# Macaron transformer block: half-step feed-forward, masked attention, second half-step feed-forward

A Trainium2 kernel in raw Bass, and a series of changes to it. Each change is traced through the code, then its result is given.

The kernel keeps the activations `x` in SBUF and runs a first feed-forward stage, an attention stage and a second feed-forward stage. Each stage gives every engine its own instruction stream inside a block, and only semaphores order one engine against another. `ffn_stage` walks chunks of 512 tokens: VectorE normalises into `xn`, TensorE transposes into `xt_ps`, ScalarE and VectorE split the result into `x_hi` and `x_lo`, and the products end in `y_ps`. `attention_plan` fixes the order of the attention events and which of the shared PSUM banks they use; query and key rows pass through `q_dram` and `k_dram`. The hooks `early` and `late` place the start and the end of the attention work inside the two feed-forward stages, on the same engines.

## The inputs

The reference program's inputs, by name, type and shape:

~~~text
L0_attn_x: float32 [8, 1024, 256]
L0_attn_wq: float32 [256, 48]
L0_attn_wk: float32 [256, 48]
L0_attn_wv: float32 [256, 256]
L0_attn_wo: float32 [256, 256]
L0_attn_head_dirs: float32 [16, 3]
L0_attn_scale: float32 [1]
L0_ffn_w_gate: int32 [768, 256]
L0_ffn_w_up: int32 [768, 256]
L0_ffn_w_down: int32 [256, 768]
~~~

## The kernel

This version passes the check below. Parts that the changes do not touch are left out, as marked.

~~~python
import math
from contextlib import ExitStack
import concourse.bass as bass
from concourse import mybir
F32 = mybir.dt.float32
F32R = mybir.dt.float32r
BF16 = mybir.dt.bfloat16
I32 = mybir.dt.int32
ALU = mybir.AluOpType
ACT = mybir.ActivationFunctionType
AX_X = mybir.AxisListType.X
P = 128
CHUNK = 512
TPC = CHUNK // P
EPS = 1e-5
W_SCALE = 1.0 / 127.0
EXACT_MAX = 2048.0
MASKED = -1.0e30
SBUF_BASE = 16512
KEPT = 6528
LATE_INVERSE, LATE_PRODUCTS, LATE_OUTPUTS, LATE_ADDS = (0, 4), ((0, 2), (1, 0)), ((0, 4), (1, 1)), ((0, 5), (1, 2))
class Buffers:
    pass
class Layout:
    def __init__(self, nc, offset):
        self.nc, self.offset = nc, offset
    def skip(self, size):
        self.offset += size
        return self.offset - size
    def sb(self, name, shape, dt):
        size = math.prod(shape[1:]) * (2 if dt == BF16 else 4)
        at = self.skip((size + 31) // 32 * 32)
        return self.nc.alloc_sbuf_tensor_at(name, shape, dt, offset=at)
def ffn_buffers(nc, ctx, g, tag, lay, x_hi, x_lo, xn, w_lo, h_hi, h_lo):
    f = Buffers()
# ... lines 36 to 43 left out
    def sem(name):
        return ctx.enter_context(nc.semaphore(f"{tag}_{name}"))
# ... lines 46 to 56 left out
def ffn_stage(nc, ctx, g, f, w_gate, w_up, w_down, x_in, x_out, hooks):
    C = w_gate.shape[0]
    HID = w_gate.shape[1]
    KC = C // P
    MH = HID // P
    T = g.x.shape[1]
    NCH = T // TPC
    OUT_SCALE = 0.5 * W_SCALE * W_SCALE
# ... lines 65 to 67 left out
    NW = KC * HID
# ... lines 69 to 74 left out
    x_loaded, stats_done, mv_done, vareps_done, rstd_done = (
        f.x_loaded, f.stats_done, f.mv_done, f.vareps_done, f.rstd_done)
    xn_done, xt_done, xhi_done, xlo_done = f.xn_done, f.xt_done, f.xhi_done, f.xlo_done
    gate_done, up_done, act_done, h_done = f.gate_done, f.up_done, f.act_done, f.h_done
    hhi_done, hlo_done, y_done, x_done, x_stored = f.hhi_done, f.hlo_done, f.y_done, f.x_done, f.x_stored
    max_done, above_done, sum_done = f.max_done, f.above_done, f.sum_done
    parts = [slice(n * NW, (n + 1) * NW) for n in range(3)]
    def view(w, n):
        k = KC if n < 2 else MH
        return w[:, n * NW:(n + 1) * NW].rearrange("p (k n) -> p k n", k=k)
    def tiles(c):
        return x[:, c * TPC:(c + 1) * TPC, :]
    def half(c, n):
        return x[:, c * TPC + 2 * n:c * TPC + 2 * n + 2, :]
    def tile(c, i):
        return x[:, c * TPC + i, :]
    def wait(eng, semaphore, value):
        if value > 0:
            eng.wait_ge(semaphore, value)
    block = ctx.enter_context(nc.Block())
    @block.sync
    def _(sp):
        def load_weight(n):
            w = (w_gate, w_up, w_down)[n]
            sp.dma_start(w_ints[:, parts[n]].rearrange("p (k n) -> p k n", k=w.shape[0] // P),
                         w.rearrange("(k p) n -> p k n", p=P)).then_inc(int_loaded[n], 16)
        if first_ffn:
            for c in range(NCH):
                wait(sp, x_loaded[c % 2], c // 2 * 16)
                sp.dma_start(tiles(c), x_in[:, c * TPC:(c + 1) * TPC, :]).then_inc(x_loaded[c % 2], 16)
                if c == 0:
                    for n in range(3):
                        load_weight(n)
        else:
            for n in range(3):
                load_weight(n)
        hooks.sync(sp)
        if x_out is not None:
            for c in range(NCH):
                sp.wait_ge(x_done, (c + 1) * 2)
                sp.dma_start(x_out[:, c * TPC:(c + 1) * TPC, :], tiles(c)).then_inc(x_stored[c % 2], 16)
            for p in range(2):
                sp.wait_ge(x_stored[p], NCH // 2 * 16)
    @block.gpsimd
    def _(pool):
        hook = hooks.gpsimd(pool)
        def rstd_of(c):
            pool.wait_ge(mv_done, c + 1 - made)
            nc.gpsimd.tensor_tensor(var_eps[:, :], mv[:, :, 1], g.eps[:, 0:TPC], ALU.add).then_inc(vareps_done, 1)
            pool.wait_ge(vareps_done, c + 1 - made)
            nc.gpsimd.tensor_tensor(rstd[:, :], var_eps[:, :], g.neg_half[:, 0:TPC],
                                    ALU.pow).then_inc(rstd_done, 1)
        def step(c):
            if c + 1 < NCH:
                rstd_of(c + 1)
            for m in range(MH):
                n = c * MH + m
                pool.wait_ge(h_done, n + 1)
                pool.wait_ge(hhi_done, n + 1)
                wait(pool, y_done, (c - 1) * 2)
                nc.gpsimd.tensor_tensor(h_lo[c % 2][:, m, :], h_sb[:, m % 3, :], h_hi[c % 2][:, m, :],
                                        ALU.subtract).then_inc(hlo_done, 1)
                hook(c, m)
        if first_ffn:
            pool.wait_ge(g.consts_done, g.N_CONSTS)
            rstd_of(0)
        pool.wait_ge(g.flag_done, 1)
        has_low = pool.value_load(g.flag[0:1, 0:1], min_val=0, max_val=1 << 30)
        with pool.If(has_low > 0):
            for n in range(3):
                if first_ffn:
                    pool.wait_ge(hi_done, n + 1)
                    source = w_f32
                else:
                    pool.wait_ge(int_loaded[n], 16)
                    nc.gpsimd.tensor_copy(f.w_loaded[:, parts[n]], w_ints[:, parts[n]]).then_inc(f32_done, 1)
                    pool.wait_ge(f32_done, n + 1)
                    source = f.w_loaded
                nc.gpsimd.tensor_tensor(w_lo[:, parts[n]], source[:, parts[n]], w_hi[:, parts[n]],
                                        ALU.subtract).then_inc(lo_done, 1)
        for c in range(NCH):
            step(c)
        hook(NCH, 0)
    @block.scalar
    def _(act):
        hook = hooks.scalar(act)
        def split_x(c):
            for kc in range(KC):
                act.wait_ge(xt_done, (c - made) * KC + kc + 1)
                nc.scalar.copy(x_hi[c % 2][:, kc, :], xt_ps[:, kc, :]).then_inc(xhi_done, 1)
        def step(c):
# ... lines 166 to 182 left out
        def f32_weight(n):
            act.wait_ge(int_loaded[n], 16)
            nc.scalar.copy(w_f32[:, parts[n]], w_ints[:, parts[n]]).then_inc(f32_done, 1)
        def high_weight(n):
            act.wait_ge(f32_done, n + 1)
            nc.scalar.copy(w_hi[:, parts[n]], w_f32[:, parts[n]]).then_inc(hi_done, 1)
        if first_ffn:
            f32_weight(0)
# ... lines 191 to 200 left out
    def _(dve):
        hook = hooks.vector(dve)
        def ln_stats(c):
            if first_ffn:
                dve.wait_ge(x_loaded[c % 2], c // 2 * 16 + 16)
            for i in range(TPC):
                last = nc.vector.bn_stats(stats[:, i, :], tile(c, i))
            last.then_inc(stats_done, 1)
        def ln_gather():
            for i in range(TPC):
                last = nc.vector.bn_aggr(mv[:, i, :], stats[:, i, :])
            last.then_inc(mv_done, 1)
        def ln_norm(c):
            dve.wait_ge(rstd_done, c + 1 - made)
            wait(dve, xt_done, (c - made) * KC)
            for i in range(TPC):
                last = nc.vector.tensor_scalar(xn[:, i, :], tile(c, i), mv[:, i, 0:1], rstd[:, i:i + 1],
                                               ALU.subtract, ALU.mult)
            last.then_inc(xn_done, 1)
        def split_x(c):
            for kc in range(KC):
                dve.wait_ge(xhi_done, (c - made) * KC + kc + 1)
                nc.vector.tensor_tensor(x_lo[c % 2][:, kc, :], xt_ps[:, kc, :], x_hi[c % 2][:, kc, :],
                                        ALU.subtract).then_inc(xlo_done, 1)
        def residual(c, n):
            dve.wait_ge(y_done, c * 2 + n + 1)
            nc.vector.scalar_tensor_tensor(out=half(c, n), in0=y_ps[:, n, :, :], scalar=OUT_SCALE,
                                           in1=half(c, n), op0=ALU.mult, op1=ALU.add).then_inc(x_done, 1)
        def step(c):
            def up(m):
                n = c * MH + m
                dve.wait_ge(act_done, n + 1)
                dve.wait_ge(up_done, n + 1)
# ... lines 234 to 272 left out
    def _(pe):
        hook = hooks.tensor(pe)
        def transpose_x(c):
            pe.wait_ge(xn_done, c + 1 - made)
            wait(pe, xlo_done, c * KC)
            hooks.free_xt(pe, c)
            for kc in range(KC):
                for i in range(TPC):
                    last = nc.tensor.transpose(xt_ps[:, kc, i * P:(i + 1) * P],
                                               xn[:, i, kc * P:(kc + 1) * P], g.ident[:, :])
                last.then_inc(xt_done, 1)
        def products(n, m, moving_hi, moving_lo, exact):
            for kc in range(KC):
# ... lines 286 to 291 left out
        def stage(exact):
            def down(c, i):
                if i == 0:
                    pe.wait_ge(hlo_done, (c + 1) * MH)
                    hooks.free_y(pe, c)
                if i % 2 == 0:
# ... lines 298 to 311 left out
            def step(c):
                pe.wait_ge(xlo_done, (c + 1) * KC)
                if c == 0 and not exact:
                    pe.wait_ge(lo_done, 3)
# ... lines 316 to 350 left out
HPG = 4
ROWS = 32
HD3 = 3
PARTS = 3
PROBS = 4
BANKS = 7
ROW_MAX = HD3 * PARTS * PARTS
ROW_ALL = ROW_MAX + PARTS
SIDE = {"MT": (230, "act", 477), "XT": (440, "act", 477), "QK": (860, "dve", 400), "V": (860, "act", 260),
        "WO": (860, "dve", 340)}
def columns(pieces):
    return sum(n for _, _, n, _ in pieces)
SEQ_PARTS = 4
class Clocks:
    SWITCH, READ, FREE = 97.0, 300.0, 110.0
    QUEUE = {"SAVE": (1900.0, 2000.0), "LK": (450.0, 2700.0), "LQ": (400.0, 2200.0), "NM": (2850.0, 1400.0),
             "OW": (500.0, 2200.0), "OR": (660.0, 2200.0), "SR": (500.0, 3000.0), "IW": (500.0, 1200.0),
             "IR": (700.0, 4000.0)}
    SMALL = (0.0, 598.25, 74.53, 368.65, -286.80)
    HUNGRY, WAITED, SINGLE, LAG, IN_MODE, TURN = 1.91, 1.84, 206.64, 3703.07, -261.99, 164.23
    def __init__(self):
        self.free = {"pe": 0.0, "act": 0.0, "dve": 0.0, "pool": 0.0, "sp": 0.0}
        self.bank = [0.0] * BANKS
        self.done = {}
        self.later = []
        self.mode = None
    def move(self, kind, ready):
        busy, landing = self.QUEUE[kind]
        self.free["sp"] = max(self.free["sp"], ready) + busy
# ... lines 380 to 383 left out
    def switch(self, mode):
        return self.SWITCH if self.mode not in (None, mode) else 0.0
# ... lines 386 to 390 left out
    def banks_at(self, k):
        return sorted(self.bank)[k - 1] + self.FREE if k else 0.0
# ... lines 393 to 396 left out
def attention_plan(NT, NG):
# ... lines 398 to 411 left out
    NE, NM = len(exp_units), len(max_units)
    def group(n):
        return n // NG, n % NG
# ... lines 415 to 425 left out
    def seen(*key):
        return done.get(key, 0.0)
    def unit_of(e):
        return exp_units[e[3]] if e[0] == "S" else max_units[e[3]]
# ... lines 430 to 455 left out
    def after(t, *e):
        c.later.append((t, e))
# ... lines 458 to 667 left out
    turn = iter(range(1 << 30))
    def lines(events):
        return [(e, tuple(next(turn) % BANKS for _ in users(e))) for e in events]
    def users(e):
        return e[2] if e[0] == "B" else (e,) if e[0] in SIDE else ()
    def bursts(half):
        return [("B", 1, tuple(("max", 1, 0, u, j, u * HPG + j) for j in range(HPG)))
                for u in (range(first_half) if half == 0 else range(first_half, NM))]
    early_work = {(2, 0): [("FOLD", 1)],
                  (14, 1): [("STAT", 1, 0), ("AGGR", 1, 0)], (14, 4): [("NORM", 1, 0)],
                  (14, 5): [("STAT", 1, 1), ("AGGR", 1, 1)],
                  (15, 0): [("XT", 1, 0, 0), ("XT", 1, 0, 1)],
                  (15, 1): [("NORM", 1, 1), ("QK", 1, 0), ("QK", 1, 1), ("V", 1, 0), ("V", 1, 1)],
                  (15, 2): [("V", 1, 2), ("V", 1, 3), ("XT", 1, 1, 0), ("XT", 1, 1, 1)],
                  (15, 3): [("QK", 1, 2), ("QK", 1, 3)]}
    values = [("V", 1, n) for n in range(per, NT)]
    first, others = bursts(0), bursts(1)
    prologue = [("CLEAR", 1), ("LK", 1, 0), ("LQ", 1, 0, 0), ("LQ", 1, 0, 1), ("LQ", 1, 1, 0)]
    prologue += [("LK", 1, g) for g in range(1, NG - 1)]
    prologue += first[:2] + values[:2] + first[2:] + values[2:] + [("MM", 1, 0, 0), ("MT", 1, 0, 0), ("NM", 1, 0, 0)]
    prologue += [("VA", 1, g) for g in range(NG - 1)] + others + [("MM", 1, 0, 1)]
    epilogue = [(e[0], 0, *e[2:]) for e, _ in body if e[0] != "B" and e[1] < 0]
    last_value = [e for e in epilogue if e[0] == "PV"]
    ending = [(e, (), ()) for e in epilogue if e[0] not in ("PV", "WO")]
# ... lines 692 to 701 left out
    def final(e):
        return e[1] <= 0 or (e[0] in ("STAT", "AGGR", "NORM", "XT") and e[2] == 0)
# ... lines 704 to 729 left out
def Attention(nc, ctx, g_, ffn1, ffn2, between, kept, large, wq, wk, wv, wo, head_dirs, scale, B):
    x = g_.x
    C = wv.shape[0]
    KC = C // P
    H = head_dirs.shape[0]
    HD = C // H
    NG = H // HPG
    T = x.shape[1]
    NT = T // B
    SEQ = NT * P
    NTC = SEQ // CHUNK
    QKW = H * HD3
    K0 = 64
    QT = 2 * P
    exp_units, early, max_units, first_half, sections, beginning, ending = attention_plan(NT, NG)
    NE, NC, NM = len(exp_units), len(exp_units) * HPG, len(max_units) * HPG
    NMH, first_max = len(max_units), first_half * HPG
    def sem(name):
        return ctx.enter_context(nc.semaphore(f"at_{name}"))
    def keep(name, shape, dt):
        return kept.sb(f"at_{name}", shape, dt)
    w_qk = keep("w_qk", [P, KC, P], F32)
# ... lines 752 to 793 left out
    with ExitStack() as psum:
        banks = psum.enter_context(nc.psum_tensor("at_banks", [P, BANKS, CHUNK], F32))
        o_ps = psum.enter_context(nc.psum_tensor("at_o_ps", [P, CHUNK], F32))
    q_dram = nc.dram_tensor("q_rows_dram", [B, H, ROWS, SEQ], BF16).ap()
    k_dram = nc.dram_tensor("k_rows_dram", [B, H, ROWS, SEQ], BF16).ap()
# ... lines 799 to 802 left out
    o_dram = nc.dram_tensor("o_rows_dram", [B, NTC, NG, HPG, ROWS, CHUNK], F32).ap()
    inv_dram = nc.dram_tensor("inv_sum_dram", [B, NTC, H, CHUNK], F32).ap()
# ... lines 805 to 827 left out
    SAVES = PARTS * PARTS * 16
    LOADS = HPG * 16
    NQ, NX = SEQ // QT, 2 * KC
    GE, GC, GM = NG * NE, NG * NC, NG * NM
# ... lines 832 to 843 left out
    KINDS = {"sync": ("SAVE", "LK", "LQ", "NM", "OW", "OR", "SR", "IW", "IR"),
# ... lines 845 to 864 left out
    def begin(where, kinds, emit):
        emit_all([x for at_chunk, x in beginning if at_chunk == where], kinds, emit, -1, lambda per, c: c - per)
    def end(kinds, emit):
        emit_all(ending, kinds, emit, B - 1, lambda per, c: (B - 1) * per + c)
    pool_waits, dve_waits, sp_waits = sem("pool_waits"), sem("dve_waits"), sem("sp_waits")
    def wait(eng, semaphore, value, passed=None):
        if not (isinstance(value, int) and value <= 0):
            w = eng.wait_ge(semaphore, value)
            if passed is not None:
                w.then_inc(passed, 1)
    def xn_of(b):
        return ffn1.xn if b < 0 else xn
    def repeated(mask, n):
        return mask[:, :].rearrange("p (o n) -> p o n", o=1).broadcast_to([P, n, P])
    def calls(db, g, u, j=0):
        return (db * NG + g) * NC + u * HPG + j
    def sync_emit(sp):
        def emit(e, used, held, b, at):
            kind, db = e[0], e[1]
            if kind == "SAVE":
                wait(sp, qk_first, at(NQ, (db + 1) * NQ), sp_waits)
                wait(sp, qk_third, at(NQ, (db + 1) * NQ), sp_waits)
                of_k, n = divmod(e[2], PARTS)
                for m in range(PARTS):
                    r = (m * PARTS + n if of_k else n * PARTS + m) * HD3
                    rows = (k_dram if of_k else q_dram)[bass.ds(b + db, 1), :, r:r + HD3, :]
                    sp.dma_start(rows.rearrange("o h d t -> (o h) d t"),
                                 qk_parts[K0 * of_k:K0 * of_k + QKW, n, :]).then_inc(k_saved if of_k else q_saved, 16)
            elif kind == "LK":
                g = e[2]
                wait(sp, k_saved, at(SAVES, (db + 1) * SAVES), sp_waits)
                wait(sp, pv_done, at(GE, ((db - 1) * NG + g + 1) * NE), sp_waits)
                rows = k_dram[bass.ds(b + db, 1), g * HPG:(g + 1) * HPG, :, :].rearrange("o h r t -> (o h r) t")
                sp.dma_start(k_rows[:, g, :], rows).then_inc(k_loaded[g], 16)
            elif kind == "LQ":
                _, _, g, c = e
                s = slice(c * CHUNK, (c + 1) * CHUNK)
                wait(sp, q_saved, at(SAVES, (db + 1) * SAVES), sp_waits)
                wait(sp, pv_done, at(GE, (db * NG + g - 2) * NE + (early if c == 0 else NE)), sp_waits)
                rows = q_dram[bass.ds(b + db, 1), g * HPG:(g + 1) * HPG, :, s].rearrange("o h r t -> (o h r) t")
                sp.dma_start(q_rows[:, g % 2, s], rows).then_inc(q_loaded[g % 2][c], 16)
            elif kind == "OW":
                _, _, g, c = e
                wait(sp, o_done, at(NG * 2, (db * NG + g) * 2 + c + 1), sp_waits)
                rows = o_dram[b + db, c, g, :, :, :].rearrange("j r t -> (j r) t")
                sp.dma_start(rows, o_t[:, g, c * CHUNK:(c + 1) * CHUNK]).then_inc(o_written[c][g // KC], 16)
            elif kind == "SR":
                c = e[2]
                for k in range(KC):
                    wait(sp, o_written[c][k], at(KC * 16, (db + 1) * KC * 16), sp_waits)
                rows = o_dram[b + db, c, :, :, HD, :].rearrange("g j (a t) -> (g j) a t", t=H * CHUNK // P)
                sp.dma_start(sums[:, c, :], rows).then_inc(sums_loaded[c], 16)
            elif kind == "IW":
                c = e[2]
                wait(sp, inv_done, at(NTC, db * NTC + c + 1), sp_waits)
                rows = inv_dram[b + db, c, :, :].rearrange("h (a t) -> (h a) t", t=H * CHUNK // P)
                sp.dma_start(rows, inv_sum[:, c, :]).then_inc(inv_written[c], 16)
            elif kind in ("OR", "IR"):
                _, _, c, k = e
                s = slice(c * CHUNK, (c + 1) * CHUNK)
                if kind == "OR":
                    wait(sp, o_written[c][k], at(KC * 16, (db + 1) * KC * 16), sp_waits)
                    wait(sp, wo_ready, at(NT, (db - 1) * NT + (c + 1) * TPC), sp_waits)
                    rows = o_dram[b + db, c, k * KC:(k + 1) * KC, :, 0:HD, :].rearrange("g j d t -> (g j) d t")
                    sp.dma_start(o_c[:, k, s], rows).then_inc(oc_loaded[c][k], 16)
                else:
                    wait(sp, inv_written[c], at(16, (db + 1) * 16), sp_waits)
                    wait(sp, on_done, at(NTC * KC, (db * NTC + c - 1) * KC + k + 1), sp_waits)
                    rows = inv_dram[b + db, c, k * P // HD:(k + 1) * P // HD, :].rearrange("h (o t) -> h o t", o=1)
                    sp.dma_start(inv_b[:, k, :], rows.broadcast_to([P // HD, HD, CHUNK])).then_inc(inv_loaded[c][k], 16)
            else:
                _, _, g, c = e
                wait(sp, max_t_done, at(NG * NTC, (db * NG + g) * NTC + c + 1), sp_waits)
                for j in range(HPG):
                    r = slice(ROWS * j + ROW_MAX, ROWS * j + ROW_ALL)
                    sp.dma_start(q_rows[r, g % 2, c * CHUNK:(c + 1) * CHUNK],
                                 max_t[r, c, :]).then_inc(maxima_loaded[c], 16)
        return emit
    def gpsimd_emit(pool):
        def emit(e, used, held, b, at):
            kind, db = e[0], e[1]
            if kind == "AGGR":
                n = db * 2 + e[2]
                wait(pool, mv_done, at(2, n + 1))
                nc.gpsimd.tensor_tensor(var_eps[:, :], mv[:, :, 1], g_.eps[:, 0:TPC],
                                        ALU.add).then_inc(vareps_done, 1)
                wait(pool, vareps_done, at(2, n + 1))
                nc.gpsimd.tensor_tensor(rstd[:, :], var_eps[:, :], g_.neg_half[:, 0:TPC],
                                        ALU.pow).then_inc(rstd_done, 1)
            elif kind == "CLEAR":
                nc.gpsimd.memset(max_parts[:], 0.0).then_inc(max_parts_cleared, 1)
                nc.gpsimd.memset(v_aug[:], 1.0).then_inc(v_cleared, 1)
                pool.wait_ge(max_parts_cleared, 1)
                pool.wait_ge(v_cleared, 1)
            elif kind == "QK":
                n = db * NQ + e[2]
                s = slice(e[2] * QT, (e[2] + 1) * QT)
                wait(pool, qk_rest_done, at(NQ, n + 1), pool_waits)
                wait(pool, q_saved, at(SAVES, db * SAVES))
                wait(pool, k_saved, at(SAVES, db * SAVES), pool_waits)
                nc.gpsimd.tensor_copy(qk_parts[:, 1, s], qk_rest[:, e[2] % 2, :]).then_inc(qk_second, 1)
                wait(pool, qk_second, at(NQ, n + 1))
                nc.gpsimd.tensor_tensor(qk_parts[:, 2, s], qk_rest[:, e[2] % 2, :], qk_parts[:, 1, s],
                                        ALU.subtract).then_inc(qk_third, 1)
            elif kind == "MM":
                _, _, g, c = e
                n = (db * NG + g) * NTC + c
                rows = max_parts[:, :, :].rearrange("p i (j r) -> p i j r", r=ROWS)
                parts = [rows[:, :, :, ROW_MAX + k] for k in range(PARTS)]
                rest = max_rest[:, c, :, :]
                m = maxima[:, c * TPC:(c + 1) * TPC, :]
                if c == 0:
                    wait(pool, max_done, at(GM, (db * NG + g) * NM + first_max), pool_waits)
                else:
                    m = maxima_all[:, :, :]
                    wait(pool, max_both, at(NG, db * NG + g + 1), pool_waits)
                wait(pool, mt_ready, at(NG * NTC, n), pool_waits)
                nc.gpsimd.tensor_copy(parts[0], m).then_inc(max_first, 1)
                wait(pool, max_first, at(NG * NTC, n + 1))
                nc.gpsimd.tensor_tensor(rest, m, parts[0], ALU.subtract).then_inc(max_rest_done, 1)
                wait(pool, max_rest_done, at(NG * NTC, n + 1), pool_waits)
                nc.gpsimd.tensor_copy(parts[1], rest).then_inc(max_second, 1)
                wait(pool, max_second, at(NG * NTC, n + 1))
                nc.gpsimd.tensor_tensor(parts[2], rest, parts[1], ALU.subtract).then_inc(max_parts_done, 1)
            elif kind == "ON":
                _, _, c, k = e
                s = slice(c * CHUNK, (c + 1) * CHUNK)
                wait(pool, oc_loaded[c][k], at(16, (db + 1) * 16), pool_waits)
                wait(pool, inv_loaded[c][k], at(16, (db + 1) * 16), pool_waits)
                nc.gpsimd.tensor_tensor(o_c[:, k, s], o_c[:, k, s], inv_b[:, k, :], ALU.mult).then_inc(on_done, 1)
            elif kind == "VA":
                g = e[2]
                wait(pool, v_copied, at(NT, (db + 1) * NT))
                wait(pool, pv_done, at(GE, ((db - 1) * NG + g + 1) * NE), pool_waits)
                hs = slice(g * HPG, (g + 1) * HPG)
                nc.gpsimd.tensor_copy(
                    v_aug[:, :, hs, 0:HD],
                    v_sb[:, :, g * HPG * HD:(g + 1) * HPG * HD].rearrange("p i (h d) -> p i h d", d=HD),
                ).then_inc(v_placed, 1)
        return emit
    def scalar_emit(act):
        def emit(e, used, held, b, at):
            kind, db = e[0], e[1]
            if kind == "S":
                _, _, g, u, j, turn = e
                n = columns(exp_units[u][1])
                if turn % HPG == 0:
                    wait(act, pv_done, at(GE, (db * NG + g) * NE + u + 1 - PROBS))
                wait(act, st_ready[j], at(GE, (db * NG + g) * NE + u + 1))
                nc.scalar.activation(probs[:, (g * NE + u) % PROBS, j, 0:n], banks[:, used[0], 0:n],
                                     ACT.Exp).then_inc(exp_done, 1)
            elif kind == "O":
                _, _, g, tc = e
                wait(act, pv_done, at(GE, (db * NG + g) * NE + (early if tc == 0 else NE)))
                wait(act, o_written[tc][g // KC], at(KC * 16, db * KC * 16))
                nc.scalar.copy(o_t[:, g, tc * CHUNK:(tc + 1) * CHUNK], o_ps[:, :]).then_inc(o_done, 1)
            elif kind == "XT":
                _, _, h, kc = e
                wait(act, xt_ready, at(NX, db * NX + h * KC + kc + 1))
                wait(act, v_ready, at(NT, db * NT + h * TPC))
                wait(act, qk_ready, at(NQ, db * NQ + h * NQ // 2))
                if b < 0:
                    act.wait_ge(rows_set, 2 * 16)
                if b + db == B:
                    act.wait_ge(q_saved, B * SAVES)
                    act.wait_ge(k_saved, B * SAVES)
                    nc.scalar.copy(ffn2.x_hi[0][:, kc, :], banks[:, used[0], :]).then_inc(xt_copied, 1)
                else:
                    nc.scalar.copy(xn_t[:, kc, :], banks[:, used[0], :]).then_inc(xt_copied, 1)
            elif kind == "QK":
                t = e[2]
                wait(act, qk_ready, at(NQ, db * NQ + t + 1))
                wait(act, q_saved, at(SAVES, db * SAVES))
                wait(act, k_saved, at(SAVES, db * SAVES))
                nc.scalar.copy(qk_parts[:, 0, t * QT:(t + 1) * QT], banks[:, used[0], 0:QT]).then_inc(qk_first, 1)
            elif kind == "MT":
                _, _, g, c = e
                n = (db * NG + g) * NTC + c
                wait(act, mt_ready, at(NG * NTC, n + 1))
                wait(act, maxima_loaded[c], at(NG * LOADS, (db * NG + g) * LOADS))
                nc.scalar.copy(max_t[:, c, :], banks[:, used[0], :]).then_inc(max_t_done, 1)
            else:
                i = e[2]
                wait(act, v_ready, at(NT, db * NT + i + 1))
                wait(act, v_placed, at(NG, db * NG))
                nc.scalar.copy(v_sb[:, i, :], banks[:, used[0], 0:C]).then_inc(v_copied, 1)
        return emit
    def vector_emit(dve):
        def token_tile(b, db, i):
            return x[:, bass.ds((b + db) % B * NT + i, 1), :].rearrange("p a c -> p (a c)")
        def emit(e, used, held, b, at):
# ... lines 1056 to 1073 left out
            elif kind == "STAT":
# ... lines 1075 to 1077 left out
                last.then_inc(stats_done, 1)
            elif kind == "AGGR":
                n = db * 2 + e[2]
                wait(dve, xn_done, at(2, n))
                wait(dve, stats_done, at(2, n + 1), dve_waits)
                for i in range(TPC):
                    last = nc.vector.bn_aggr(mv[:, i, :], stats[:, i, :])
                last.then_inc(mv_done, 1)
            elif kind == "NORM":
                h = e[2]
                n = db * 2 + h
                wait(dve, rstd_done, at(2, n + 1))
                wait(dve, xt_ready, at(NX, n * KC))
                if b < 0:
                    dve.wait_ge(ffn1.xt_done, x.shape[1] // TPC * KC)
                for i in range(TPC):
                    last = nc.vector.tensor_scalar(xn_of(b)[:, i, :], token_tile(b, db, h * TPC + i), mv[:, i, 0:1],
                                                   rstd[:, i:i + 1], ALU.subtract, ALU.mult)
                last.then_inc(xn_done, 1)
            elif kind == "XT":
                if b + db == B:
                    kc = e[3]
                    wait(dve, xt_copied, at(NX, db * NX + kc + 1))
                    nc.vector.tensor_tensor(ffn2.x_lo[0][:, kc, :], banks[:, used[0], :], ffn2.x_hi[0][:, kc, :],
                                            ALU.subtract).then_inc(ffn2.xlo_done, 1)
            elif kind == "QK":
                n = db * NQ + e[2]
                wait(dve, qk_first, at(NQ, n + 1))
                wait(dve, qk_third, at(NQ, db * NQ + e[2] - 1))
                s = slice(e[2] * QT, (e[2] + 1) * QT)
                nc.vector.tensor_tensor(qk_rest[:, e[2] % 2, :], banks[:, used[0], 0:QT], qk_parts[:, 0, s],
                                        ALU.subtract).then_inc(qk_rest_done, 1)
            elif kind == "max":
                _, _, g, m, j, turn = e
# ... lines 1112 to 1132 left out
            else:
                i = e[2]
                wait(dve, wo_ready, at(NT, db * NT + i + 1))
                nc.vector.tensor_tensor(token_tile(b, db, i), banks[:, used[0], 0:C], token_tile(b, db, i),
                                        ALU.add).then_inc(x_done, 1)
        return emit
    def tensor_emit(pe):
# ... lines 1140 to 1153 left out
        def emit(e, used, held, b, at):
            kind, db = e[0], e[1]
            free = {}
            for h in held:
                if h is not None and h[0] == "XT" and b + h[1] == B:
                    pe.wait_ge(ffn2.xlo_done, h[3] + 1)
                elif h is not None:
                    semaphore, per, count = freed(h)
                    free[per, semaphore.name] = semaphore, per, max(count, free.get((per, semaphore.name), (0, 0, count))[2])
            for semaphore, per, count in free.values():
                wait(pe, semaphore, at(per, count))
            if kind == "B":
                for m in e[2]:
# ... lines 1167 to 1194 left out
            elif kind == "PV":
# ... lines 1196 to 1202 left out
                for k, off, n, o in pieces:
                    for j in range(HPG):
                        last = nc.tensor.matmul(o_ps[ROWS * j:ROWS * (j + 1), off:off + n],
                                                v_aug[:, k, g * HPG + j, :],
                                                probs[:, (g * NE + u) % PROBS, j, o:o + n],
                                                start=(u in (0, early)), stop=(u in (early - 1, NE - 1)))
                last.then_inc(pv_done, 1)
            elif kind == "MT":
                _, _, g, c = e
                wait(pe, max_parts_done, at(NG * NTC, (db * NG + g) * NTC + c + 1))
                for i in range(TPC):
                    last = nc.tensor.matmul(banks[:, used[0], i * P:(i + 1) * P], max_parts[:, i, :],
                                            ident_bf[:, :], start=True, stop=True)
                last.then_inc(mt_ready, 1)
            elif kind == "XT":
                _, _, h, kc = e
                wait(pe, xn_done, at(2, db * 2 + h + 1))
                if b < 0 and h == 0:
                    pe.wait_ge(ffn1.xlo_done, x.shape[1] // TPC * KC)
                for i in range(TPC):
                    last = nc.tensor.transpose(banks[:, used[0], i * P:(i + 1) * P],
                                               xn_of(b)[:, i, kc * P:(kc + 1) * P], g_.ident[:, :])
                last.then_inc(xt_ready, 1)
            elif kind == "QK":
                h, t = e[2] // 2, e[2] % 2 * QT
                wait(pe, xt_copied, at(NX, db * NX + (h + 1) * KC))
                for kc in range(KC):
                    last = nc.tensor.matmul(banks[:, used[0], 0:QT], w_qk[:, kc, :], xn_t[:, kc, t:t + QT],
# ... lines 1231 to 1239 left out
            else:
# ... lines 1241 to 1244 left out
                for kc in range(KC):
                    last = nc.tensor.matmul(banks[:, used[0], 0:C], o_c[:, kc, i * P:(i + 1) * P], w_o[:, kc, :],
                                            start=(kc == 0), stop=(kc == KC - 1))
                last.then_inc(wo_ready, 1)
        return emit
    self = Buffers()
    self.early, self.late = Buffers(), Buffers()
    def early_sync(sp):
        sp.dma_start(dirs[:, :], head_dirs.rearrange("h d -> (h d)").rearrange("(o n) -> o n", o=1)
# ... lines 1254 to 1257 left out
        sp.dma_start(w_qk[:, :, 0:QKW], wq.rearrange("(k p) n -> p k n", p=P)).then_inc(loaded, 16)
        sp.dma_start(w_v[:, :, :], wv.rearrange("(k p) n -> p k n", p=P)).then_inc(v_loaded, 16)
        sp.wait_ge(ones_set, 1)
        for dram in (q_dram, k_dram):
            rest = dram.rearrange("b h r t -> (b h) r t")[:, ROW_MAX:ROWS, :]
            ones = minus_one[:, :].rearrange("p (o t) -> p o t", o=1).broadcast_to([P, ROWS - ROW_MAX, SEQ])
            sp.dma_start(rest, ones).then_inc(rows_set, 16)
        sp.wait_ge(rows_set, 2 * 16)
        emit = sync_emit(sp)
        for e in [("SAVE", 1, n) for n in range(2 * PARTS)]:
            emit(e, (), (), -1, lambda per, c: c - per)
    def early_gpsimd(pool):
        emit = gpsimd_emit(pool)
        def hook(c, m):
            if (c, m) == (1, 0):
                pool.wait_ge(ffn1.hi_done, 3)
                pool.wait_ge(g_.flag_done, 1)
                nc.gpsimd.memset(minus_one[:], -1.0).then_inc(ones_set, 1)
                nc.gpsimd.memset(future[:], 0.0).then_inc(masks_cleared, 1)
                nc.gpsimd.memset(past[:], 0.0).then_inc(masks_cleared, 1)
                pool.wait_ge(masks_cleared, 2)
                nc.gpsimd.affine_select(out=future[:], in_=future[:], compare_op=ALU.is_ge, fill=MASKED,
                                        base=0, pattern=[[-1, P]], channel_multiplier=1).then_inc(masks_done, 1)
                nc.gpsimd.affine_select(out=past[:], in_=past[:], compare_op=ALU.is_ge, fill=MASKED,
                                        base=0, pattern=[[1, P]], channel_multiplier=-1).then_inc(masks_done, 1)
            begin((c, m), KINDS["gpsimd"], emit)
        return hook
    def early_scalar(act):
        emit = scalar_emit(act)
        return lambda c, m: begin((c, m), KINDS["scalar"], emit)
    def early_vector(dve):
        emit = vector_emit(dve)
        nc.vector.memset(w_qk[:], 0.0).then_inc(qk_cleared, 1)
        return lambda c, m: begin((c, m), KINDS["vector"], emit)
    def early_tensor(pe):
        emit = tensor_emit(pe)
        return lambda c, m: begin((c, m), KINDS["tensor"], emit)
    def nothing(pe, c):
        pass
    self.early.sync, self.early.gpsimd, self.early.scalar = early_sync, early_gpsimd, early_scalar
    self.early.vector, self.early.tensor = early_vector, early_tensor
    self.early.free_xt, self.early.free_y = nothing, nothing
    def main(stage):
        block = stage.enter_context(nc.Block())
        @block.sync
        def _(sp):
            sp.dma_start(w_o[:, :, :], wo.rearrange("(k p) n -> p k n", p=P)).then_inc(o_loaded, 16)
            run(KINDS["sync"], sync_emit(sp))
        @block.gpsimd
        def _(pool):
            run(KINDS["gpsimd"], gpsimd_emit(pool))
        @block.scalar
        def _(act):
            run(KINDS["scalar"], scalar_emit(act))
        @block.vector
        def _(dve):
            run(KINDS["vector"] + ("WO",), vector_emit(dve))
        @block.tensor
        def _(pe):
            run(KINDS["tensor"] + ("WO",), tensor_emit(pe))
    self.main = main
    def late_sync(sp):
        end(KINDS["sync"], sync_emit(sp))
    def late_gpsimd(pool):
        emit = gpsimd_emit(pool)
        def hook(c, m):
            if (c, m) in LATE_PRODUCTS:
                k = LATE_PRODUCTS.index((c, m))
                for e, used, held in [x for x in ending if x[0][0] == "ON" and x[0][2] == k]:
                    emit(e, used, held, B - 1, lambda per, n: (B - 1) * per + n)
# ... lines 1328 to 1330 left out
        def hook(c, m):
            if c < 0:
                end(("O",), emit)
            if (c, m) == (1, 0):
                for k in range(KC):
                    act.wait_ge(o_written[NTC - 1][k], B * KC * 16)
# ... lines 1337 to 1339 left out
        return ps[:, i % TPC // 2, i % 2, :]
    def late_vector(dve):
        emit = vector_emit(dve)
        def hook(c, m):
            if (c, m) == LATE_INVERSE:
                end(("RC",), emit)
            if (c, m) in LATE_ADDS:
                k = LATE_ADDS.index((c, m))
                for i in range(k * TPC, (k + 1) * TPC):
                    dve.wait_ge(wo_ready, (B - 1) * NT + i + 1)
                    row = x[:, (B - 1) * NT + i, :]
                    nc.vector.tensor_tensor(row, out_of(i), row, ALU.add).then_inc(x_done, 1)
        return hook
    def late_tensor(pe):
        def hook(c, m):
            if (c, m) in LATE_OUTPUTS:
                k = LATE_OUTPUTS.index((c, m))
                pe.wait_ge(on_done, ((B - 1) * NTC + k + 1) * KC)
                if k == 0:
                    pe.wait_ge(o_done, B * NG * 2)
                else:
                    pe.wait_ge(ffn2.xlo_done, 2 * KC)
                for i in range(k * TPC, (k + 1) * TPC):
                    for kc in range(KC):
                        last = nc.tensor.matmul(out_of(i), o_c[:, kc, i * P:(i + 1) * P], w_o[:, kc, :],
                                                start=(kc == 0), stop=(kc == KC - 1))
                    last.then_inc(wo_ready, 1)
        return hook
    def late_free_xt(pe, c):
        if c == 2:
            pe.wait_ge(x_done, B * NT)
    def late_free_y(pe, c):
        if c == 0:
            pe.wait_ge(x_done, (B - 1) * NT + TPC)
    self.late.sync, self.late.gpsimd, self.late.scalar = late_sync, late_gpsimd, late_scalar
    self.late.vector, self.late.tensor = late_vector, late_tensor
    self.late.free_xt, self.late.free_y = late_free_xt, late_free_y
    return self
def macaron(nc, x_in, wq, wk, wv, wo, head_dirs, scale, w_gate, w_up, w_down, out):
    B, SEQ, C = x_in.shape
    T = B * SEQ // P
    KC, MH = C // P, w_gate.shape[1] // P
    W = 3 * KC * MH * P
    x_tiles = x_in.rearrange("b (i p) c -> p (b i) c", p=P)
    out_tiles = out.rearrange("b (i p) c -> p (b i) c", p=P)
    with ExitStack() as ctx:
# ... lines 1386 to 1396 left out
        g.flag_done = ctx.enter_context(nc.semaphore("flag_done"))
        g.consts_done = ctx.enter_context(nc.semaphore("consts_done"))
        g.N_CONSTS = 5
        with ExitStack() as psum:
            g.gate_up = psum.enter_context(nc.psum_tensor("gate_up", [P, 2, 2, CHUNK], F32))
            g.xt_ps = psum.enter_context(nc.psum_tensor("xt_ps", [P, KC, CHUNK], F32))
            g.y_ps = psum.enter_context(nc.psum_tensor("y_ps", [P, TPC // 2, 2, C], F32))
# ... lines 1404 to 1431 left out
            def _(pool):
                nc.gpsimd.memset(g.ones[:], 1.0).then_inc(g.consts_done, 1)
                nc.gpsimd.memset(g.neg_half[:], -0.5).then_inc(g.consts_done, 1)
                nc.gpsimd.memset(g.ident[:], 0.0).then_inc(g.consts_done, 1)
                nc.gpsimd.memset(g.eps[:], EPS).then_inc(g.consts_done, 1)
                pool.wait_ge(g.consts_done, 4)
                nc.gpsimd.affine_select(out=g.ident[:], in_=g.ident[:], compare_op=ALU.not_equal, fill=1.0,
                                        base=0, pattern=[[-1, P]], channel_multiplier=1).then_inc(g.consts_done, 1)
# ... lines 1440 to 1445 left out
def kernel(L0_attn_x, L0_attn_wq, L0_attn_wk, L0_attn_wv, L0_attn_wo, L0_attn_head_dirs, L0_attn_scale,
# ... lines 1447 to 1458 left out
    aps = [nc.dram_tensor(name, a.shape, mybir.dt.from_np(a.dtype), kind="ExternalInput").ap()
           for name, a in arrays.items()]
    out = nc.dram_tensor("out", arrays["x_in"].shape, F32, kind="ExternalOutput").ap()
# ... lines 1462 to 1465 left out
~~~

## The check

Each version is built for the chip and then run in the instruction-level simulator with its race detector on. The run must end, and the outputs must be finite and agree with the reference within bounds. A version can fail by a data race (a PSUM bank conflict among them), a semaphore race, a deadlock, NaN or inf, wrong values, a read of memory that it has not written, or a refusal by the build. The simulator fills memory that was never written with NaN and refuses most reads of bytes that still belong to an earlier tile.

## Change 1, to the kernel above

~~~diff
--- before.py
+++ after.py
@@ -1268,6 +1268,7 @@
             emit(e, (), (), -1, lambda per, c: c - per)
     def early_gpsimd(pool):
         emit = gpsimd_emit(pool)
+        save = sync_emit(pool)
         def hook(c, m):
             if (c, m) == (1, 0):
                 pool.wait_ge(ffn1.hi_done, 3)
@@ -1281,6 +1282,9 @@
                 nc.gpsimd.affine_select(out=past[:], in_=past[:], compare_op=ALU.is_ge, fill=MASKED,
                                         base=0, pattern=[[1, P]], channel_multiplier=-1).then_inc(masks_done, 1)
             begin((c, m), KINDS["gpsimd"], emit)
+            if c == x.shape[1] // TPC:
+                for e in [("SAVE", 1, n) for n in range(2 * PARTS - 2, 2 * PARTS)]:
+                    save(e, (), (), -1, lambda per, c: c - per)
         return hook
     def early_scalar(act):
         emit = scalar_emit(act)
~~~

The change makes the gpsimd hook issue the last two early `SAVE` events after the last chunk, while the loop in `early_sync` still issues all `2 * PARTS` of them. Two things are to be checked: whether `k_saved` reaches a multiple of `SAVES` only when all of that batch's key rows have landed, and whether all writes to the same `k_dram` rows are ordered against each other.

The six events of `early_sync` split by `divmod(e[2], PARTS)`: 0 to 2 save queries, 3 to 5 save keys, three copies each. SP thus raises `k_saved` by nine times 16, which is 144, or `SAVES`. The hook's loop runs once, from `hook(NCH, 0)`, and its events 4 and 5 add six copies, 96, from Pool. No printed line makes either engine wait for the other's copies. `LK` waits for `(db + 1) * SAVES`, so 144 is also met by SP's event 3 and Pool's six, 48 + 96, while SP's other six are in flight. The count then settles at 240, and a second batch's 288 is reached after three of its nine key copies.

Events 4 and 5 name the same `k_dram` slices `r:r + HD3` of batch 0 on both queues, behind the same `qk_first` and `qk_third` waits. The DMA page of the Trainium skill orders copies only by a completion semaphore, so these writes are unordered too, although their bytes agree. What breaks is `k_saved`: two unordered sets of increments feed one count, and its waits pass on either.

Verdict: it fails with a semaphore race.

Result: the version failed with a semaphore race.

~~~text
SemaphoreRace: SP (I-215) increments semaphore 187:at_k_saved from 96 to 112 and is not ordered after Pool (I-7638)'s wait for it >= 96, which can be met by Pool (I-725) (incremented it to 16), Pool (I-726) (incremented it to 32), Pool (I-727) (incremented it to 48), Pool (I-730) (incremented it to 64), Pool (I-731) (incremented it to 80), Pool (I-732) (incremented it to 96) and also by Pool (I-726) (incremented it to 32), Pool (I-727) (incremented it to 48), Pool (I-730) (incremented it to 64), Pool (I-731) (incremented it to 80), Pool (I-732) (incremented it to 96) and this update: on hardware the wait may pass after either.
~~~

## Change 2, to the kernel above

~~~diff
--- before.py
+++ after.py
@@ -1366,14 +1366,14 @@
                     last.then_inc(wo_ready, 1)
         return hook
     def late_free_xt(pe, c):
-        if c == 2:
+        if c == 3:
             pe.wait_ge(x_done, B * NT)
     def late_free_y(pe, c):
         if c == 0:
             pe.wait_ge(x_done, (B - 1) * NT + TPC)
     self.late.sync, self.late.gpsimd, self.late.scalar = late_sync, late_gpsimd, late_scalar
     self.late.vector, self.late.tensor = late_vector, late_tensor
-    self.late.free_xt, self.late.free_y = late_free_xt, late_free_y
+    self.late.free_xt, self.late.free_xn, self.late.free_y = late_free_xt, nothing, late_free_y
     return self
 def macaron(nc, x_in, wq, wk, wv, wo, head_dirs, scale, w_gate, w_up, w_down, out):
     B, SEQ, C = x_in.shape
~~~

The change makes `late_free_xt` wait on `x_done` at chunk 3 instead of chunk 2, and sets a `free_xn` hook on `self.late` to `nothing`. Two things are to be checked: whether `nothing` is in scope and `free_xn` needs no counterpart on `self.early`, and whether the chunk 2 transposes into `xt_ps` are ordered after the `LATE_ADDS` reads of `out_of(i)`.

`nothing` is defined in `Attention` above the assignment that names it. `ln_norm` waits on `rstd_done` and `xt_done` and goes straight to its loop, and no printed line calls `free_xn`. The new attribute is never read, so `self.early` needs no counterpart.

The outputs at `(1, 1)` wait for `ffn2.xlo_done` of `2 * KC`, then write `out_of(i)` for the last `TPC` tiles. The adds at `(1, 2)` read them and raise `x_done`. In the kernel, `late_free_xt` holds chunk 2 until all `B * NT` adds are done, which can be met only if PE issues those outputs before chunk 2's transposes.

With `if c == 3:` the chunk 2 call returns at once. `transpose_x(2)` is left with `xlo_done` of `2 * KC`, already reached before the outputs, and `xn_done`, which counts `ln_norm` and not the adds; it would cover them only if VectorE ran `ln_norm(2)` after `(1, 2)`, an order set in lines left out, and then the kernel's wait at chunk 2 would be needless. The transposes then refill the `xt_ps` banks, 512 fp32 each, while VectorE may still be reading the sums. The PSUM page of the Trainium skill says that a PE write and a VectorE read of one bank and quadrant collide without arbitration.

Verdict: it fails with a data race.

Result: the version failed with a data race.

~~~text
PsumBankConflict: PSUM bank conflict (core 0): DVE READ(xt_ps) and the earlier PE WRITE(xt_ps) both use PSUM bank 4, partitions 0-31, and nothing orders them: the earlier instruction is PE instruction #8634 and engine DVE is only synchronized with PE instructions through #8613. Two engines may not access one 2048-byte PSUM bank within the same 32-partition quadrant at the same time, reads included and whether or not their bytes overlap (here partitions 0-127 on PE and 0-127 on DVE): the bank is one single-ported RAM per partition and the hardware does not arbitrate. On trn2 the NEFF runs to completion and NRT reports TRAINIUM_NC_ERROR_TYPE_PSUM_COLLISION (NRT_EXEC_COMPLETED_WITH_ERR, code 1004), a colliding read can return corrupted data and a colliding Activation or DVE write is mostly dropped; measured for every pairing of a PE write, an Activation read or write and a DVE read or write in one block, clean across quadrants and across banks. Order the two with a semaphore wait, or put them on different banks. (neuron-cc's scheduler fences such pairs, in a pass concourse does not run; Tile serializes the accesses to each PSUM bank.)
[cut]
~~~

## Change 3, to the kernel above

~~~diff
--- before.py
+++ after.py
@@ -17,8 +17,8 @@
 EXACT_MAX = 2048.0
 MASKED = -1.0e30
 SBUF_BASE = 16512
-KEPT = 6528
-LATE_INVERSE, LATE_PRODUCTS, LATE_OUTPUTS, LATE_ADDS = (0, 4), ((0, 2), (1, 0)), ((0, 4), (1, 1)), ((0, 5), (1, 2))
+KEPT = 4352
+LATE_INVERSE, LATE_PRODUCTS, LATE_OUTPUTS, LATE_ADDS = (0, 3), ((0, 1), (0, 5)), ((0, 5), (1, 5)), ((0, 5), (1, 5))
 class Buffers:
     pass
 class Layout:
@@ -91,13 +91,15 @@
     def wait(eng, semaphore, value):
         if value > 0:
             eng.wait_ge(semaphore, value)
+    def ints(n):
+        return w_ints[:, parts[n]].rearrange("p (k n) -> p k n", k=KC if n < 2 else MH)
+    def weights(n):
+        return (w_gate, w_up, w_down)[n].rearrange("(k p) n -> p k n", p=P)
     block = ctx.enter_context(nc.Block())
     @block.sync
     def _(sp):
         def load_weight(n):
-            w = (w_gate, w_up, w_down)[n]
-            sp.dma_start(w_ints[:, parts[n]].rearrange("p (k n) -> p k n", k=w.shape[0] // P),
-                         w.rearrange("(k p) n -> p k n", p=P)).then_inc(int_loaded[n], 16)
+            sp.dma_start(ints(n), weights(n)).then_inc(int_loaded[n], 16)
         if first_ffn:
             for c in range(NCH):
                 wait(sp, x_loaded[c % 2], c // 2 * 16)
@@ -105,9 +107,6 @@
                 if c == 0:
                     for n in range(3):
                         load_weight(n)
-        else:
-            for n in range(3):
-                load_weight(n)
         hooks.sync(sp)
         if x_out is not None:
             for c in range(NCH):
@@ -146,6 +145,7 @@
                     pool.wait_ge(hi_done, n + 1)
                     source = w_f32
                 else:
+                    pool.dma_start(ints(n), weights(n)).then_inc(int_loaded[n], 16)
                     pool.wait_ge(int_loaded[n], 16)
                     nc.gpsimd.tensor_copy(f.w_loaded[:, parts[n]], w_ints[:, parts[n]]).then_inc(f32_done, 1)
                     pool.wait_ge(f32_done, n + 1)
@@ -213,6 +213,7 @@
         def ln_norm(c):
             dve.wait_ge(rstd_done, c + 1 - made)
             wait(dve, xt_done, (c - made) * KC)
+            hooks.free_xn(dve, c)
             for i in range(TPC):
                 last = nc.vector.tensor_scalar(xn[:, i, :], tile(c, i), mv[:, i, 0:1], rstd[:, i:i + 1],
                                                ALU.subtract, ALU.mult)
@@ -674,12 +675,13 @@
         return [("B", 1, tuple(("max", 1, 0, u, j, u * HPG + j) for j in range(HPG)))
                 for u in (range(first_half) if half == 0 else range(first_half, NM))]
     early_work = {(2, 0): [("FOLD", 1)],
-                  (14, 1): [("STAT", 1, 0), ("AGGR", 1, 0)], (14, 4): [("NORM", 1, 0)],
-                  (14, 5): [("STAT", 1, 1), ("AGGR", 1, 1)],
-                  (15, 0): [("XT", 1, 0, 0), ("XT", 1, 0, 1)],
-                  (15, 1): [("NORM", 1, 1), ("QK", 1, 0), ("QK", 1, 1), ("V", 1, 0), ("V", 1, 1)],
-                  (15, 2): [("V", 1, 2), ("V", 1, 3), ("XT", 1, 1, 0), ("XT", 1, 1, 1)],
-                  (15, 3): [("QK", 1, 2), ("QK", 1, 3)]}
+                  (13, 1): [("STAT", 1, 0), ("AGGR", 1, 0)], (13, 5): [("NORM", 1, 0)],
+                  (14, 0): [("XT", 1, 0, 0), ("XT", 1, 0, 1)],
+                  (14, 1): [("QK", 1, 0), ("QK", 1, 1), ("V", 1, 0), ("V", 1, 1)],
+                  (14, 2): [("V", 1, 2), ("V", 1, 3)],
+                  (14, 3): [("STAT", 1, 1), ("AGGR", 1, 1)], (14, 5): [("NORM", 1, 1)],
+                  (15, 0): [("XT", 1, 1, 0), ("XT", 1, 1, 1)],
+                  (15, 1): [("QK", 1, 2), ("QK", 1, 3)]}
     values = [("V", 1, n) for n in range(per, NT)]
     first, others = bursts(0), bursts(1)
     prologue = [("CLEAR", 1), ("LK", 1, 0), ("LQ", 1, 0, 0), ("LQ", 1, 0, 1), ("LQ", 1, 1, 0)]
@@ -1089,7 +1091,7 @@
                 wait(dve, rstd_done, at(2, n + 1))
                 wait(dve, xt_ready, at(NX, n * KC))
                 if b < 0:
-                    dve.wait_ge(ffn1.xt_done, x.shape[1] // TPC * KC)
+                    dve.wait_ge(ffn1.xt_done, (x.shape[1] // TPC - 1 + h) * KC)
                 for i in range(TPC):
                     last = nc.vector.tensor_scalar(xn_of(b)[:, i, :], token_tile(b, db, h * TPC + i), mv[:, i, 0:1],
                                                    rstd[:, i:i + 1], ALU.subtract, ALU.mult)
@@ -1217,8 +1219,8 @@
             elif kind == "XT":
                 _, _, h, kc = e
                 wait(pe, xn_done, at(2, db * 2 + h + 1))
-                if b < 0 and h == 0:
-                    pe.wait_ge(ffn1.xlo_done, x.shape[1] // TPC * KC)
+                if b < 0:
+                    pe.wait_ge(ffn1.xlo_done, (x.shape[1] // TPC - 1 + h) * KC)
                 for i in range(TPC):
                     last = nc.tensor.transpose(banks[:, used[0], i * P:(i + 1) * P],
                                                xn_of(b)[:, i, kc * P:(kc + 1) * P], g_.ident[:, :])
@@ -1292,11 +1294,18 @@
     def early_tensor(pe):
         emit = tensor_emit(pe)
         return lambda c, m: begin((c, m), KINDS["tensor"], emit)
-    def nothing(pe, c):
+    def nothing(eng, c):
         pass
+    def early_free_xt(pe, c):
+        if c == x.shape[1] // TPC - 1:
+            pe.wait_ge(v_copied, TPC)
+            pe.wait_ge(qk_rest_done, NQ // 2)
+    def early_free_xn(dve, c):
+        if c == x.shape[1] // TPC - 1:
+            dve.wait_ge(xt_ready, KC)
     self.early.sync, self.early.gpsimd, self.early.scalar = early_sync, early_gpsimd, early_scalar
     self.early.vector, self.early.tensor = early_vector, early_tensor
-    self.early.free_xt, self.early.free_y = nothing, nothing
+    self.early.free_xt, self.early.free_xn, self.early.free_y = early_free_xt, early_free_xn, nothing
     def main(stage):
         block = stage.enter_context(nc.Block())
         @block.sync
@@ -1366,14 +1375,14 @@
                     last.then_inc(wo_ready, 1)
         return hook
     def late_free_xt(pe, c):
-        if c == 2:
+        if c == 3:
             pe.wait_ge(x_done, B * NT)
     def late_free_y(pe, c):
         if c == 0:
             pe.wait_ge(x_done, (B - 1) * NT + TPC)
     self.late.sync, self.late.gpsimd, self.late.scalar = late_sync, late_gpsimd, late_scalar
     self.late.vector, self.late.tensor = late_vector, late_tensor
-    self.late.free_xt, self.late.free_y = late_free_xt, late_free_y
+    self.late.free_xt, self.late.free_xn, self.late.free_y = late_free_xt, nothing, late_free_y
     return self
 def macaron(nc, x_in, wq, wk, wv, wo, head_dirs, scale, w_gate, w_up, w_down, out):
     B, SEQ, C = x_in.shape
~~~

The change shrinks `KEPT`, reschedules early and late attention work, loads the second FFN's weights from gpsimd only when `has_low` is positive, and adds `free_xn` and early `free_xt` waits. Two things are to be checked: whether `early_free_xt` and `early_free_xn` guard `xt_ps` and `ffn1.xn` without a circular wait, and whether the late outputs at `(1, 5)` and neighbouring transposes never overwrite unread `xt_ps` data.

`early_free_xn` holds chunk 15's `ln_norm` for `xt_ready` of `KC`, raised by the `XT` events at `(14, 0)`; those need `ffn1.xlo_done` only through chunk 14. `early_free_xt` waits for four `V` copies and `NQ // 2` remainders from `(14, 1)` and `(14, 2)`. None of these needs chunk 15, so no circle forms as long as each engine reaches these hooks before its own chunk 15 work, which lines left out decide.

The outputs at `(1, 5)` wait for `2 * KC` splits, chunks 0 and 1. Chunk 2's transposes either precede them, with their splits uncounted, or follow them with no wait for the adds, since `late_free_xt` now acts at chunk 3. No printed wait closes either case, but `(0, 5)` comes first.

There `LATE_OUTPUTS` and `LATE_ADDS` now name the same step. `gate_up` takes four of eight PSUM banks, `xt_ps` and `y_ps` take `KC` each, so `C` is at most 256, and tiles 0 and 1, selected by `i % 2`, share one 2 KiB bank of `y_ps`. The add of tile 0 waits for `wo_ready` of `(B - 1) * NT + 1`, its own product only. PE may still be writing tile 1 while VectorE reads that bank: a bank conflict.

Verdict: it fails with a data race.

Result: the version failed with a data race.

~~~text
PsumBankConflict: PSUM bank conflict (core 0): DVE READ(y_ps) and the earlier PE WRITE(y_ps) both use PSUM bank 6, partitions 0-31, and nothing orders them: the earlier instruction is PE instruction #8565 and engine DVE is only synchronized with PE instructions through #8563. Two engines may not access one 2048-byte PSUM bank within the same 32-partition quadrant at the same time, reads included and whether or not their bytes overlap (here partitions 0-127 on PE and 0-127 on DVE): the bank is one single-ported RAM per partition and the hardware does not arbitrate. On trn2 the NEFF runs to completion and NRT reports TRAINIUM_NC_ERROR_TYPE_PSUM_COLLISION (NRT_EXEC_COMPLETED_WITH_ERR, code 1004), a colliding read can return corrupted data and a colliding Activation or DVE write is mostly dropped; measured for every pairing of a PE write, an Activation read or write and a DVE read or write in one block, clean across quadrants and across banks. Order the two with a semaphore wait, or put them on different banks. (neuron-cc's scheduler fences such pairs, in a pass concourse does not run; Tile serializes the accesses to each PSUM bank.)
[cut]
~~~
